# A change to a kernel

A Trainium2 kernel in raw Bass. Each change is traced through the code before it is run; then its result is given, and at the end why.

## The inputs

From the reference program:

~~~python
kernel_name = 'mk_macaron_d4_jaxref_r8_44bd70'
~~~

The reference program's inputs, by name, type and shape:

~~~text
L0_attn_x: float32 [4, 1024, 128]
L0_attn_w_qkv: float32 [384, 128]
L0_attn_b_qkv: float32 [384]
L0_attn_w_out: float32 [128, 128]
L0_attn_b_out: float32 [128]
L0_ffn_w1_w: float32 [512, 128]
L0_ffn_w1_s: float32 [512]
L0_ffn_w2_w: float32 [512, 128]
L0_ffn_w2_s: float32 [512]
L0_ffn_h1_w: float32 [512, 512]
L0_ffn_h1_s: float32 [512]
L0_ffn_h2_w: float32 [512, 512]
L0_ffn_h2_s: float32 [512]
L0_ffn_w3_w: float32 [128, 512]
L0_ffn_w3_s: float32 [128]
L1_attn_in_proj_w: float32 [512, 128]
L1_attn_conv_w: float32 [256, 1, 4]
L1_attn_conv_b: float32 [256]
L1_attn_x_proj_w: float32 [32, 256]
L1_attn_dt_proj_w: float32 [256, 256]
L1_attn_dt_proj_b: float32 [256]
L1_attn_out_proj_w: float32 [128, 256]
L1_attn_A_log: float32 [16]
L1_attn_D_param: float32 [256]
L1_ffn_gate_w: float32 [8, 128]
L1_ffn_gate_b: float32 [8]
L1_ffn_w1: float32 [8, 128, 128]
L1_ffn_b1: float32 [8, 128]
L1_ffn_w2: float32 [8, 128, 128]
L1_ffn_b2: float32 [8, 128]
L1_ffn_w3: float32 [8, 128, 128]
L1_ffn_b3: float32 [8, 128]
L2_attn_in_proj_w: float32 [256, 128]
L2_attn_conv_w: float32 [128, 2]
L2_attn_conv_b: float32 [128]
L2_attn_x_proj_w: float32 [96, 128]
L2_attn_dt_proj_w: float32 [128, 64]
L2_attn_dt_proj_b: float32 [128]
L2_attn_A_log: float32 [128, 16]
L2_attn_Dp: float32 [128]
L2_attn_out_proj_w: float32 [128, 128]
L2_attn_mnorm_g: float32 [128]
L2_attn_mnorm_b: float32 [128]
L2_attn_n1_g: float32 [128]
L2_attn_n1_b: float32 [128]
L2_attn_n2_g: float32 [128]
L2_attn_n2_b: float32 [128]
L2_attn_n3_g: float32 [128]
L2_attn_n3_b: float32 [128]
L2_attn_ffn_w1: float32 [512, 128]
L2_attn_ffn_w2: float32 [128, 512]
L2_attn_fe_w: float32 [128, 128]
L2_attn_fe_b: float32 [128]
L2_ffn_router_w: float32 [128, 8]
L2_ffn_w1: float32 [8, 128, 128]
L2_ffn_w2: float32 [8, 128, 128]
L2_ffn_shared_gate_up: float32 [128, 256]
L2_ffn_shared_down: float32 [128, 128]
L2_ffn_shared_gate_w: float32 [128, 1]
L3_attn_Wq: float32 [128, 128]
L3_attn_Wk: float32 [128, 128]
L3_attn_Wv: float32 [128, 128]
L3_attn_Wp: float32 [128, 128]
L3_attn_bp: float32 [128]
L3_attn_conv_w: float32 [128, 3]
L3_attn_conv_b: float32 [128]
L3_ffn_Wr: float32 [8, 128]
L3_ffn_br: float32 [8]
L3_ffn_W1: float32 [8, 512, 128]
L3_ffn_b1: float32 [8, 512]
L3_ffn_W2: float32 [8, 128, 512]
L3_ffn_b2: float32 [8, 128]
L3_ffn_gamma: float32 [128]
L3_ffn_beta: float32 [128]
~~~

## The kernel

This version passes the check below. Parts that the changes do not touch are left out, as marked.

~~~python
import concourse.bass as bass
from concourse import mybir
from collections import namedtuple
P = 128
T = 4096
NB, S = 4, 1024
C = 512
NC_ = T // C
TILE = 128
TPC = C // TILE
NH, HD = 16, 8
E8 = 8
# ... lines 13 to 31 left out
N3 = {"q": 0, "k": 128, "v": 256, "p": 384}
# ... lines 33 to 75 left out
Norm = namedtuple("Norm", "at key src ready pair dst free gain bias pace centred twin", defaults=(1.0, False, None))
# ... lines 77 to 90 left out
    out, before = {}, {}
# ... lines 92 to 94 left out
        before[place] = release
# ... lines 96 to 98 left out
    out, before = {}, {}
# ... lines 100 to 102 left out
        before[place] = release
    return out
def build(nc, x_t, w0, w1, w2, w3, n0, n1, n2, n3, rw, cols, rows, mats, rope, zero, out):
# ... lines 106 to 178 left out
    w3n = at("attn3_weights", [P, N3_COLS], F32, nat + 4 * (N1_COLS + N2_COLS))
    assert place[0] <= 229344, place[0]
    psum = nc.alloc_psum_tensor("banks", [P, 8, C], F32)
# ... lines 182 to 200 left out
    def col(name, i=0):
        return colv[:, COLS[name] + i:COLS[name] + i + 1]
    def chunk(c):
        return X[:, c * C:(c + 1) * C]
    ident = matf[:, 0:P]
# ... lines 206 to 208 left out
        for half in range(2):
# ... lines 210 to 217 left out
        eng.matmul(o, wh, hi, start=first, stop=False)
        eng.matmul(o, wl, hi, start=False, stop=False)
        return eng.matmul(o, wh, lo, start=False, stop=last)
    on_pe, on_act, on_dve, on_pool, on_sp = [], [], [], [], []
    x_ready = [lambda c=c: (x_in[c], 16 if c < 2 else 32) for c in range(NC_)]
    norms, xn_uses = [], []
# ... lines 224 to 233 left out
    def sp_setup(eng):
        yield 0.0
        eng.dma_start(chunk(0), x_t[:, 0:C]).then_inc(x_in[0], 16)
        eng.dma_start(matf[:, :], mats[:, 0:KEPT_MATS]).then_inc(s.mats_in, 16)
        eng.dma_start(colv[:, :], cols).then_inc(s.mats_in, 16)
        eng.dma_start(chunk(1), x_t[:, C:2 * C]).then_inc(x_in[1], 16)
# ... lines 240 to 242 left out
        for half in range(2):
# ... lines 244 to 246 left out
        for c in range(2, NC_):
            yield 16.0 + 8 * (c // 2)
            eng.dma_start(chunk(c), x_t[:, c * C:(c + 1) * C]).then_inc(x_in[c], 16)
# ... lines 250 to 258 left out
        eng.tensor_tensor(tanh_cols[:, 0:4], colv[:, COLS["s1"]:COLS["s1"] + 4], halves[:, :],
                          ALU.mult).then_inc(s.const_ready)
# ... lines 261 to 294 left out
        out, before = [], {}
# ... lines 296 to 305 left out
    def pe_norm_in(eng):
        for n, (m, (b, free)) in enumerate(zip(norms, norm_banks())):
# ... lines 308 to 316 left out
            for t in range(TPC):
                sl = slice(t * TILE, (t + 1) * TILE)
# ... lines 319 to 349 left out
    def dve_norm_flat(eng):
        for n, (m, (b, _)) in enumerate(zip(norms, norm_banks())):
# ... lines 352 to 358 left out
            for t in range(TPC):
                sl = slice(t * TILE, (t + 1) * TILE)
# ... lines 361 to 363 left out
    def act_norm_rows(eng):
        for n, (m, (b, _)) in enumerate(zip(norms, norm_banks())):
# ... lines 366 to 372 left out
            if m.twin:
                eng.wait_ge(*m.twin())
                for t in range(TPC):
                    sl = slice(t * TILE, (t + 1) * TILE)
                    eng.activation(flat_once[:, sl], psum[:, b, sl], ACT.Copy, scale=rstd[:, k, 1, t:t + 1])
            for t in range(TPC):
                sl, r = slice(t * TILE, (t + 1) * TILE), t + TPC if m.twin else t
                z = eng.activation(flat[:, k, sl], psum[:, b, sl], ACT.Copy, scale=rstd[:, k, 1, r:r + 1])
            z.then_inc(s.norm_rows)
    def pe_norm_back(eng):
        for n, (m, (b, _)) in enumerate(zip(norms, norm_banks())):
            yield m.at + 6.6 * m.pace
            eng.wait_ge(*norm_scaled(n))
            for t in range(TPC):
                sl = slice(t * TILE, (t + 1) * TILE)
# ... lines 388 to 433 left out
        for k, (when, before, dst, src) in enumerate(staged):
# ... lines 435 to 441 left out
        for k, (when, before, dst, src) in enumerate(staged):
# ... lines 443 to 481 left out
        begin = ffn_b[i] - (28.0 if i else 25.0) if i % NC_ == 0 else ffn_b[i] - FFN_US - 16.0
        norms.append(Norm(begin, key, lambda: chunk(c), x_ready[c], lambda: (s.ffn_gt, 4 * i + 4), None, None, None, None))
        x_ready[c] = lambda: (s.ffn_done, i + 1)
# ... lines 485 to 566 left out
        for i, begin in enumerate(ffn_b):
# ... lines 568 to 591 left out
    def act_ffn_hidden(eng):
        for i, begin in enumerate(ffn_b):
            for o in range(8):
# ... lines 595 to 599 left out
                if j == 64:
                    eng.wait_ge(s.found_out0, 64 * NB)
                    eng.wait_ge(s.found_out1, 64 * NB)
# ... lines 603 to 607 left out
        for i, begin in enumerate(ffn_b):
# ... lines 609 to 628 left out
    def dve_ffn_last(eng):
        for i in range(len(ffn_b)):
            yield ffn_last_at(i) + 3.0
            xs = chunk(i % NC_)
# ... lines 633 to 647 left out
    for half in range(2):
        for i in range(TPC * (half + 1)):
            q0 = max(0, i * TILE - half * C)
# ... lines 651 to 655 left out
    STEPS = [(*step[:6], GROUP_US * step[6] / us_, GROUP_US * step[7] / us_) for step in STEPS]
# ... lines 657 to 670 left out
    SEARCH = [(i, 0, 2, 0, (i + 1) * TILE) for i in range(2)] + \
# ... lines 672 to 688 left out
        begin = group_at[4 * b]
        for half in range(2):
# ... lines 691 to 726 left out
    def sp_attn_setup(eng):
        yield 60.0
        eng.dma_start(rope_t[:, :, :], rope).then_inc(s.at_in, 16)
        eng.dma_start(w0n[:, :], n0).then_inc(s.at_in, 16)
# ... lines 731 to 745 left out
    def pe_ring(eng):
        for n, (when, key) in enumerate(items):
# ... lines 748 to 768 left out
            elif kind == "search":
# ... lines 770 to 772 left out
                i, j0, per, k0, k1 = SEARCH[m]
                diag, width = k1 == (i + 1) * TILE, k1 - k0
                for j in range(per):
                    for side in range(2):
                        h = 2 * (j0 + j) + side
                        z = eng.matmul(ring_bank(n, side)[:, j * width:(j + 1) * width], q_of(g, h, i * TILE, (i + 1) * TILE),
                                       k_of(g, h, k0, k1), start=True, stop=not diag, tile_position=(64 * side, 0))
# ... lines 780 to 782 left out
            elif kind == "turn":
                g = key[1]
                eng.wait_ge(s.at_top, g + 1)
                z = eng.matmul(bank[0:32, 0:TILE], gr_t[:, 0, 256 * (g % 2):256 * (g % 2) + 32], ident, start=True, stop=True)
# ... lines 787 to 791 left out
    def dve_ring(eng):
        for n, (when, key) in enumerate(items):
# ... lines 794 to 797 left out
            if kind == "proj":
# ... lines 799 to 802 left out
                for table in range(2):
                    z = eng.scalar_tensor_tensor(out=turned(t, table), in0=ring_bank(n, table),
                                                 scalar=col(("bq", "bqs", "bk", "bks")[2 * side + table]),
                                                 in1=rope_t[:, table, half * C:half * C + C], op0=ALU.add, op1=ALU.mult)
                z.then_inc(s.ring_free)
            elif kind == "v":
# ... lines 809 to 814 left out
                for t in range(TPC):
                    v = eng.tensor_tensor(rows_v[:, t, :, 0:HD],
                                          bank[:, t * TILE:(t + 1) * TILE].rearrange("p (h c) -> p h c", c=HD),
                                          rowv[:, ROWS["bv"]:ROWS["bv"] + P].rearrange("p (h c) -> p h c", c=HD), ALU.add)
                v.then_inc(s.ring_free)
            elif kind == "search":
                _, g, m = key
                i, j0, per, k0, k1 = SEARCH[m]
                if m == 0 and g >= 2:
                    eng.wait_ge(s.shift_out, 16 * (g - 1))
                b0 = 1 + 2 * ring_slot[n]
                o = best_of(g)[:, :, i] if k0 == 0 else rest_of(g)[:, :, i - 4]
                eng.tensor_reduce(o.rearrange("p (n s) -> p s n", s=2)[:, :, j0:j0 + per],
                                  psum[:, b0:b0 + 2, 0:per * (k1 - k0)].rearrange("p s (n c) -> p s n c", n=per), AX.X,
# ... lines 829 to 832 left out
            elif kind == "turn":
                eng.tensor_scalar(low_of(key[1]), bank[0:32, 0:TILE], -1.0, None, ALU.mult).then_inc(s.ring_free)
            else:
                xs = chunk(2 * key[1] + key[2])
                eng.scalar_tensor_tensor(out=xs, in0=bank, scalar=col("bo"), in1=xs, op0=ALU.add,
                                         op1=ALU.add).then_inc(s.ring_free)
    def turns():
        for b in range(NB):
# ... lines 841 to 843 left out
    def pool_turned(eng):
        for t, b, half, side, when in turns():
            t0, t1 = turned(t, 0), turned(t, 1)
            yield when + 3.4
            eng.wait_ge(s.ring_free, ring_no["proj", b, half, side] + 1)
            eng.tensor_tensor(t0, t0, t1, ALU.add).then_inc(s.at_full)
            yield when + 6.0
            eng.wait_ge(s.at_hi, t + 1)
            eng.tensor_tensor(t1, t0, parts_t[:, t % 2, 0, :], ALU.subtract).then_inc(s.at_rest)
            yield when + 9.0
            eng.wait_ge(s.at_mid, t + 1)
            eng.tensor_tensor(parts_t[:, t % 2, 2, :], t1, parts_t[:, t % 2, 1, :], ALU.subtract).then_inc(s.at_parts)
    def act_turned(eng):
        for t, b, half, side, when in turns():
# ... lines 858 to 866 left out
        for t, b, half, side, when in turns():
# ... lines 868 to 872 left out
    def sp_stacks(eng):
        for g in range(GROUPS):
# ... lines 875 to 882 left out
            for h in range(2):
                for side, order in ((0, Q_PART), (1, K_PART)):
                    for n, part in enumerate(order):
                        at_ = 64 * h + HD * n
                        src = parts_d[b, side, part].rearrange("(j h d) t -> h d j t", h=2, d=HD)[h, :, 2 * (g % 4):2 * (g % 4) + 2]
                        dst = qs_t[at_:at_ + HD, k, :, :] if side == 0 else ks_t[at_:at_ + HD, k, h:4:2, :]
# ... lines 889 to 905 left out
    def units():
        for g in range(GROUPS):
            for n, (half, i, q0, diag, u0, count, _, _) in enumerate(STEPS):
# ... lines 909 to 921 left out
        bank = min(score_used, key=score_used.get)
# ... lines 923 to 932 left out
    def pe_scores(eng):
        for u, g, when, n, of in units():
            half, i, q0, diag = STEPS[n][:4]
            width = C - q0
# ... lines 937 to 941 left out
            elif score_at[u] == 0:
                eng.wait_ge(*normed(("at", NC_ - 1)))
            elif score_at[u] in (3, 4):
# ... lines 945 to 948 left out
            bank, cols_ = psum[:, score_at[u], :], slice(half * C + q0, half * C + C)
# ... lines 950 to 958 left out
    def act_exp(eng):
        for u, g, when, n, of in units():
# ... lines 961 to 969 left out
            eng.activation(weight_tile(u)[:, 0:width], psum[:, score_at[u], 0:width], ACT.Exp,
                           scale=HD ** -0.5).then_inc(s.at_exp)
    diag_units = [u0 + k for half, i, q0, diag, u0, count, _, _ in STEPS if diag for k in range(count)]
# ... lines 973 to 983 left out
    def pe_rows(eng):
        for g in range(GROUPS):
            for n, (half, i, q0, diag, u0, count, _, _) in enumerate(STEPS):
# ... lines 987 to 998 left out
                per, width = 4 // count, C - q0
                for k in range(4):
                    c9 = 9 * (4 * (g % 4) + k)
                    y = eng.matmul(psum[32 * k:32 * k + 32, 7, q0:C], v_of(g // 4)[:, i, c9:c9 + 32],
# ... lines 1003 to 1005 left out
    def act_found(eng):
        for g in range(GROUPS):
            for half in range(2):
# ... lines 1009 to 1012 left out
                elif g == 0 and half == 0:
                    eng.wait_ge(s.ffn_w3, NC_)
                eng.activation(found(g % 4, half), psum[:, 7, :], ACT.Copy).then_inc(s.at_acc)
    def sp_found(eng):
        for g in range(GROUPS):
            for half in range(2):
# ... lines 1019 to 1027 left out
                eng.dma_start(den_t, found_d[b, half, :, HD, :].rearrange("h (j c) -> h j c", c=64)).then_inc(s.den_in, 16)
# ... lines 1029 to 1032 left out
                eng.dma_start(num_t, found_d[b, half, :, 0:HD, :]).then_inc(s.num_in, 16)
# ... lines 1034 to 1038 left out
                eng.dma_start(recs_t, rec_d[b, half][:, None, :].broadcast_to([NH, HD, C])).then_inc(s.rec_in, 16)
    def halves_of_batches():
        for b in range(NB):
# ... lines 1042 to 1066 left out
    for c in range(NC_):
        x_ready[c] = lambda c=c: (s.ring_free, ring_no["out", c // 2, c % 2] + 1)
# ... lines 1069 to 1090 left out
    def pe_bias(eng):
# ... lines 1092 to 1094 left out
        for e in range(E8):
            z = eng.matmul(psum[:, 1, e:e + 1], w1k[:, e, :], col("l1b2", e), start=True, stop=True)
# ... lines 1097 to 1099 left out
        eng.matmul(psum[0:E8, 1, P:2 * P], bias1[:, 0, :], ident, start=True, stop=True).then_inc(s.bias_turn)
# ... lines 1101 to 1112 left out
    def sp_native(eng):
# ... lines 1114 to 1116 left out
        eng.dma_start(w1n[:, :], n1).then_inc(s.nat_in, 16)
        eng.dma_start(w2n[:, :], n2).then_inc(s.nat_in, 16)
        eng.dma_start(w3n[:, :], n3).then_inc(s.nat_in, 16)
# ... lines 1120 to 1153 left out
    def pe_gates(eng):
        base = 0
        for n, (when, kind, key) in enumerate(gated):
# ... lines 1157 to 1168 left out
            for t in range(TPC):
                sl, o0 = slice(t * TILE, (t + 1) * TILE), 2 * ne * t
                eng.matmul(psum[:, gate_bank(n), o0:o0 + 2 * ne], hi[:, sl], routerr[:, w:w + 2 * ne], start=True, stop=False)
                z = eng.matmul(psum[:, gate_bank(n), o0:o0 + ne + ne % 2], lo[:, sl], routerr[:, w:w + ne + ne % 2], start=False, stop=True)
# ... lines 1173 to 1176 left out
            eng.matmul(psum[0:TPC * ne, gate_bank(n), 0:TILE], gate_out_tile(n, kind), ident, start=True, stop=True).then_inc(s.gate_turn)
# ... lines 1178 to 1195 left out
    def dve_gates(eng):
        step, pows = 0, 0
        for n, (when, kind, key) in enumerate(gated):
# ... lines 1199 to 1279 left out
            elif kind == "l2":
# ... lines 1281 to 1350 left out
    def plan_moe(key, kind, c, begin, xp_release, keep=None, pace=1.0):
        at_ = begin - 22.0 - NORM_US * pace
        norms.append(Norm(at_, key, lambda: chunk(c), x_ready[c], xp_release, None, None, None, None, pace))
# ... lines 1354 to 1365 left out
    def plan_moe1(begin):
        for c in range(NC_):
# ... lines 1368 to 1374 left out
            x_ready[c] = lambda cc=cc: (s.m1_done, cc + 1)
    def m1_items(after):
        for cc, begin in enumerate(m1_at):
# ... lines 1378 to 1380 left out
        for cc, begin in enumerate(m1_at):
# ... lines 1382 to 1404 left out
    def act_m1_first(eng):
        for k, cc, e, when in m1_items(1.2):
# ... lines 1407 to 1413 left out
            eng.activation(p1_of(k)[0], psum[:, 2 + k % 2, :], ACT.Relu, bias=col("l1b1", e))
            eng.activation(h1_of(k), psum[:, 2 + k % 2, :], ACT.Relu, bias=col("l1b1", e)).then_inc(s.m1_h1)
# ... lines 1416 to 1459 left out
    def dve_m1_x(eng):
        for cc, begin in enumerate(m1_at):
            yield begin + M1_US * (E8 - 1) + 11.0
            xs = chunk(cc % NC_)
            eng.wait_ge(s.m1_z3, E8 * (cc + 1))
            eng.tensor_tensor(xs, psum[:, 6, :], xs, ALU.add).then_inc(s.m1_done)
# ... lines 1466 to 1470 left out
    ACROSS = (0, 2, 4, 6, 1, 3, 5, 7)
# ... lines 1472 to 1474 left out
    def numbered(names):
        return {name: n + 1 for n, name in enumerate(names.split())}
    MA_PE = numbered("in0 in1 gate0 gate1 dt0 dt1 bc bs bg out")
    MA_ACT = numbered("tail0 tail1 silu0 sz0 silu1 sz1 abs0 abs1 exp0 exp1 ln0 ln1 bt g")
    MA_DVE = numbered("conv0 conv1 m0 m1 m0a dt0 m1a dt1 ct gm y0a y0 y1a y1 x")
# ... lines 1480 to 1485 left out
    for i, c in enumerate(ACROSS):
        norms.append(Norm(ma_at[i] - 15.0, ("ma", i), lambda c=c: chunk(c), x_ready[c], None, None, None, None, None, 1.25))
        xn_uses.append((ma_at[i] - 15.0, ("ma", i), lambda i=i: ma_pe(i, "gate1")))
        x_ready[c] = lambda i=i: ma_dve(i, "x")
    def ma_tile(i, name):
        return wa_t[:, 8 * (i % MA_LANES) + ("xc0", "xc1", "sz0", "sz1", "a0", "m0", "a1", "m1").index(name), :]
# ... lines 1492 to 1497 left out
    for bank, uses in MA_BANKS.items():
# ... lines 1499 to 1501 left out
        before = ma_bank[i, name][1]
# ... lines 1503 to 1516 left out
    def act_ma_front(eng, chunks):
        for i in chunks:
# ... lines 1519 to 1523 left out
            for blk in range(2):
# ... lines 1525 to 1527 left out
                eng.activation(t, t, ACT.Silu, bias=col("m1cb", blk)).then_inc(ma_act(i, f"silu{blk}")[0])
# ... lines 1529 to 1533 left out
    def dve_ma_conv(eng, chunks):
        for i in chunks:
            count = 6 * i
            c = ACROSS[i]
            for blk in range(2):
# ... lines 1539 to 1545 left out
                eng.tensor_scalar(t, v, col("m1conv", 6 + blk), None, ALU.mult).then_inc(s.ma_conv)
                count += 1
                for d in range(1, 4):
                    w = col("m1conv", 2 * (3 - d) + blk)
# ... lines 1550 to 1562 left out
    def pe_ma_back(eng, chunks):
        for i in chunks:
# ... lines 1565 to 1589 left out
            eng.matmul(psum[:, 3, :], ones[0:16, :], ma_tile(i, "a1")[0:16, :], start=True, stop=True).then_inc(ma_pe(i, "bg")[0])
# ... lines 1591 to 1597 left out
    def act_ma_back(eng, chunks):
        for i in chunks:
            a0, a1 = ma_tile(i, "a0"), ma_tile(i, "a1")
            yield ma_at[i] + 16.0
            eng.wait_ge(*ma_pe(i, "dt0"))
            eng.activation(a0, psum[:, 4, :], ACT.Abs, bias=col("m1dtb", 0)).then_inc(ma_act(i, "abs0")[0])
            yield ma_at[i] + 18.2
            eng.wait_ge(*ma_pe(i, "dt1"))
            eng.activation(a1, psum[:, 5, :], ACT.Abs, bias=col("m1dtb", 1)).then_inc(ma_act(i, "abs1")[0])
            for o, a in enumerate((a0, a1)):
# ... lines 1608 to 1610 left out
            for o, a in enumerate((a0, a1)):
# ... lines 1612 to 1617 left out
            eng.activation(a0[0:16, :], psum[0:16, 6, :], ACT.Copy).then_inc(ma_act(i, "bt")[0])
            yield ma_at[i] + 37.2
            eng.wait_ge(*ma_pe(i, "bg"))
            eng.activation(a0, psum[:, 3, :], ACT.Copy).then_inc(ma_act(i, "g")[0])
    def dve_ma_back(eng, chunks):
        for i in chunks:
            a, m = (ma_tile(i, "a0"), ma_tile(i, "a1")), (ma_tile(i, "m0"), ma_tile(i, "m1"))
            xc, sz = (ma_tile(i, "xc0"), ma_tile(i, "xc1")), (ma_tile(i, "sz0"), ma_tile(i, "sz1"))
            for o in range(2):
                yield ma_at[i] + 17.5 + 2.3 * o
                eng.wait_ge(*ma_act(i, f"abs{o}"))
                eng.tensor_scalar(m[o], psum[:, 4 + o, :], col("m1dtb", o), 0.0, ALU.add, ALU.max).then_inc(ma_dve(i, f"m{o}")[0])
# ... lines 1630 to 1644 left out
            for k in range(2):
                yield ma_at[i] + 40.3 + 2.2 * k
                eng.wait_ge(*ma_dve(i, "gm"))
                eng.scalar_tensor_tensor(out=xc[k], in0=xc[k], scalar=col("m1D", k), in1=g, op0=ALU.mult,
# ... lines 1649 to 1653 left out
            xs = chunk(ACROSS[i])
            eng.wait_ge(*ma_pe(i, "out"))
            eng.tensor_tensor(xs, psum[:, 5, :], xs, ALU.add).then_inc(ma_dve(i, "x")[0])
# ... lines 1657 to 1664 left out
    def plan_moe2(begin):
        for c in range(NC_):
# ... lines 1667 to 1669 left out
            for e in range(9):
                u = 9 * cc + e
                assert len(spread) == m2_u(u)
                spread.append((m2_at[cc] + M2_US * e + (2.6 if e < 8 else 4.6), ("m2", cc), e, (s.m2_z2, u + 1)))
            x_ready[c] = lambda cc=cc: (s.m2_done, cc + 1)
    def m2_items(after, shared=0.0):
        for cc, begin in enumerate(m2_at):
            for e in range(9):
                yield 9 * cc + e, cc, e, begin + M2_US * e + after + (shared if e == 8 else 0.0)
    def pe_m2_first(eng):
        for k, cc, e, when in m2_items(0.0):
# ... lines 1681 to 1688 left out
            elif k == 72:
                eng.wait_ge(s.m2_h, 72)
                eng.wait_ge(*mb_dve(7, "yd"))
            elif k == 73:
                eng.wait_ge(s.m2_up, 8)
                eng.wait_ge(s.st_h, NS * NC_)
            elif e == 1:
                eng.wait_ge(s.m2_up, cc)
            elif e == 0:
# ... lines 1698 to 1741 left out
    def pe_m2_second(eng):
        for k, cc, e, when in m2_items(5.0, 1.0):
# ... lines 1744 to 1749 left out
            eng.matmul(psum[:, m2_acc(cc)[0], :], w2k[:, e, :], gt_of(m2_u(k)), start=e == 0, stop=e == 8).then_inc(s.m2_z2)
    def dve_m2_x(eng):
        for cc, begin in enumerate(m2_at):
            yield begin + M2_US * 8 + 7.6
            xs = chunk(cc % NC_)
            eng.wait_ge(s.m2_z2, 9 * (cc + 1))
            eng.tensor_tensor(xs, psum[:, m2_acc(cc)[0], :], xs, ALU.add).then_inc(s.m2_done)
# ... lines 1757 to 1765 left out
    MB_PE = numbered("s x z d bc dt out f0 f1 f2 f3 g fe")
    MB_ACT = numbered("sc tail cv silu sz d cr b0 abs m b1 exp ln b2 oc h0 h1 h2 h3")
    MB_DVE = numbered("conv r0 r1 dl u yd addf fb")
# ... lines 1769 to 1802 left out
    MISC = (("s", 12.0, "act", "sc"), ("x", 16.0, "dve", "conv"), ("z", 17.5, "act", "sz"), ("d", 25.0, "act", "d"),
            ("bc", 28.5, "dve", "r0"), ("dt", 30.5, "act", "m"), ("out", 99.7, "act", "oc"), ("f0", 139.0, "act", "h0"),
# ... lines 1805 to 1808 left out
        for name, after, who, step in MISC:
# ... lines 1810 to 1816 left out
    for i, c in enumerate(ACROSS):
        t0 = mb_at[i]
        norms.append(Norm(t0, ("h", i), lambda c=c: chunk(c), x_ready[c], None, None, None, col("n1g"), col("n1b"), PACE, True,
                          (lambda i=i: mb_pe(i - 1, "s")) if i else (lambda: (s.m1_z2, 128))))
        xn_uses.append((t0, ("h", i), lambda i=i: mb_pe(i, "z")))
        norms.append(Norm(t0 + 106.0, ("m", i), lambda i=i: sz_of(i), lambda i=i: mb_act(i, "oc"), None, None, None,
                          col("mg"), col("mb"), PACE, True))
        xn_uses.append((t0 + 106.0, ("m", i), lambda i=i: (s.mb_addm, i + 1)))
        norms.append(Norm(t0 + 124.0, ("f", i), lambda i=i: src_of(i), lambda i=i: (s.mb_addm, i + 1), None, None, None,
                          col("n2g"), col("n2b"), PACE, True))
        xn_uses.append((t0 + 124.0, ("f", i), lambda i=i: mb_pe(i, "g")))
        norms.append(Norm(t0 + 163.0, ("e", i), lambda i=i: src_of(i), lambda i=i: mb_dve(i, "addf"), None, None, None,
                          col("n3g"), col("n3b"), PACE, True))
        xn_uses.append((t0 + 163.0, ("e", i), lambda i=i: mb_pe(i, "fe")))
        x_ready[c] = lambda i=i: (s.mb_x, i + 1)
    def pe_mb(eng, chunks):
        for i in chunks:
            for name, after, _, _ in MISC:
# ... lines 1835 to 1841 left out
                if name == "s":
                    eng.wait_ge(*norm_scaled(norm_no["h", i]))
                    for t in range(TPC):
                        sl = slice(t * TILE, (t + 1) * TILE)
                        z = eng.transpose(bank[:, sl], flat_once[:, sl], ident)
                elif name == "x":
                    eng.wait_ge(*normed(("h", i)))
                    z = eng.matmul(bank, w2n[:, 0:P], xn(("h", i)), start=True, stop=True)
                elif name == "z":
                    z = eng.matmul(bank, w2n[:, P:2 * P], xn(("h", i)), start=True, stop=True)
                elif name == "d":
                    eng.wait_ge(*mb_act(i, "silu"))
                    z = eng.matmul(bank[0:64, :], w2n[:, N2["xdt"]:N2["xdt"] + 64], xc_of(i), start=True, stop=True)
                elif name == "bc":
                    z = eng.matmul(bank[0:96, :], w2n[:, N2["xbc"]:N2["xbc"] + 96], xc_of(i), start=True, stop=True)
                elif name == "dt":
                    eng.wait_ge(*mb_act(i, "d"))
                    z = eng.matmul(bank, w2n[0:64, N2["dt"]:N2["dt"] + P], d64, start=True, stop=True)
                elif name == "out":
                    eng.wait_ge(s.mb_yz, i + 1)
                    z = eng.matmul(bank, w2n[:, N2["o"]:N2["o"] + P], xc_of(i), start=True, stop=True)
                elif name == "g":
# ... lines 1864 to 1868 left out
                elif name == "fe":
# ... lines 1870 to 1877 left out
    def act_mb(eng, chunks):
        for i in chunks:
# ... lines 1880 to 1893 left out
            eng.activation(xc_of(i), misc_bank(i, "x"), ACT.Copy, scale=col("m2conv", 1)).then_inc(sem)
            yield t0 + 22.5
            eng.wait_ge(*mb_dve(i, "conv"))
            eng.activation(xc_of(i), xc_of(i), ACT.Silu, bias=col("m2cb")).then_inc(sem)
# ... lines 1898 to 1916 left out
            eng.activation(u_of(i), misc_bank(i, "dt"), ACT.Abs, bias=col("m2dtb")).then_inc(sem)
            if i >= 2:
                eng.wait_ge(s.st_da, NS * (i - 1))
            eng.activation(dl_of(i), misc_bank(i, "dt"), ACT.Relu, bias=col("m2dtb")).then_inc(sem)
            yield t0 + 36.0
            eng.wait_ge(*mb_dve(i, "r0"))
# ... lines 1923 to 1931 left out
            eng.wait_ge(*mb_dve(i, "r1"))
# ... lines 1933 to 1942 left out
    def dve_mb(eng, chunks):
        for i in chunks:
# ... lines 1945 to 1949 left out
            taken = eng.scalar_tensor_tensor(out=xc[:, 1:C], in0=v[:, 0:C - 1], scalar=col("m2conv", 0), in1=xc[:, 1:C],
                                             op0=ALU.mult, op1=ALU.add)
            if c % 2:
                eng.wait_ge(*mb_act(ACROSS.index(c - 1), "tail"))
                taken = eng.scalar_tensor_tensor(out=xc[:, 0:1], in0=tails[:, c - 1, 0, 3:4], scalar=col("m2conv", 0),
# ... lines 1955 to 1957 left out
            eng.wait_ge(*mb_act(i, "b0"))
            if i:
                eng.wait_ge(*mb_act(i - 1, "b2"))
            eng.tensor_tensor(rest_t[0:96, :], misc_bank(i, "bc")[0:96, :], bcb[0:96, :], ALU.subtract).then_inc(sem)
            yield t0 + 38.5
            eng.wait_ge(*mb_act(i, "b1"))
# ... lines 1964 to 1972 left out
            eng.scalar_tensor_tensor(out=xc, in0=xc, scalar=col("m2D"), in1=psum[:, 2, :], op0=ALU.mult,
# ... lines 1974 to 1979 left out
            eng.scalar_tensor_tensor(out=src, in0=misc_bank(i, "fe"), scalar=col("feb"), in1=src, op0=ALU.add,
                                     op1=ALU.add).then_inc(sem)
    def pool_mb(eng, chunks):
        for i in chunks:
# ... lines 1984 to 1992 left out
            eng.tensor_tensor(chunk(c), chunk(c), src, ALU.add).then_inc(s.mb_x)
# ... lines 1994 to 2010 left out
    def pe_state_zb(eng):
        for q, i, n, when in state_items(-3.2):
# ... lines 2013 to 2015 left out
            elif q == 1:
                eng.wait_ge(s.gate_step, M2_FIRST_GATES)
            elif q == 2:
# ... lines 2019 to 2021 left out
            if n == 0:
                eng.wait_ge(*mb_act(i, "b2"))
# ... lines 2024 to 2073 left out
    def pe_state_sum(eng):
        for q, i, n, when in state_items(6.8):
# ... lines 2076 to 2084 left out
            eng.matmul(psum[:, 2, :], ident, cc_of(q), start=n == 1, stop=n == NS - 1).then_inc(s.st_acc)
    def pe_fold(eng):
# ... lines 2087 to 2089 left out
        for o in range(4):
            w = N2["f1"] + o * P
            z = eng.transpose(psum[:, 6, o * P:(o + 1) * P], w2n[:, w:w + P], ident)
# ... lines 2093 to 2119 left out
    def plan_moe3(begin):
        for c in range(NC_):
            cc = len(m3_at)
            t0 = begin + M3_CHUNK * c
            m3_at.append(t0)
            plan_moe(("m3", cc), "l3", c, t0, lambda cc=cc: (s.m3_z1, 4 * E8 * (cc + 1)), lambda cc=cc: (s.m3_done, cc + 1))
            for e in range(E8):
                assert len(spread) == m3_u(E8 * cc + e)
                u = E8 * cc + e
                spread.append((t0 + 4 * M3_US * (e + 1) + 5.1, ("m3", cc), e, (s.moe_add, u + 1)))
            norms.append(Norm(t0 + 54.0, ("y", cc), lambda cc=cc: xn(("m3", cc)),
                              lambda cc=cc: (s.moe_add, E8 * (cc + 1)), None, lambda cc=cc: xn(("m3", cc)), None,
                              col("l3g"), col("l3be")))
            x_ready[c] = lambda cc=cc: (s.m3_done, cc + 1)
    def m3_blocks(after):
        for cc, begin in enumerate(m3_at):
# ... lines 2136 to 2142 left out
        return main[:, 12 + j % 4, :]
    def pe_m3_first(eng):
        for j, cc, e, f, when in m3_blocks(0.0):
            yield when
            if e == 0 and f == 0:
                eng.wait_ge(*paired(("m3", cc)))
            if cc == 0 and f == 0:
                eng.wait_ge(s.wl_lo, w3_base + 2 * (e + 1))
            if j == 0:
                eng.wait_ge(s.m2_h, 144)
            elif j == 1:
                eng.wait_ge(s.m2_up, 16)
            else:
                eng.wait_ge(s.m3_h, j - 1)
# ... lines 2157 to 2163 stand in the diff
        for j, cc, e, f, when in m3_blocks(1.2):
            yield when
            eng.wait_ge(s.m3_z1, j + 1)
            if j >= 6:
                eng.wait_ge(s.m3_z2, j - 5)
            else:
                eng.wait_ge(s.m2_z2, 144)
            if j >= 4:
                eng.wait_ge(s.m3_lo, j - 3)
            bias = col("l3b1", 4 * e + f)
            eng.activation(pair_3(j)[0], psum[:, 2 + j % 2, :], ACT.Relu, bias=bias)
            eng.activation(h3_of(j), psum[:, 2 + j % 2, :], ACT.Relu, bias=bias).then_inc(s.m3_h)
    def dve_m3_lo(eng):
        for j, cc, e, f, when in m3_blocks(2.9):
# ... lines 2178 to 2181 left out
    def pe_m3_second(eng):
        for j, cc, e, f, when in m3_blocks(4.2):
# ... lines 2184 to 2187 left out
            elif f == 0 and k == 1:
                eng.wait_ge(s.m2_done, 15)
            elif f == 0:
                eng.wait_ge(s.moe_wt, k - 1)
            if k in (64, 65) and f == 0:
                eng.wait_ge(*la_dve(3, "dm1" if k == 64 else "x1"))
# ... lines 2194 to 2196 left out
    def dve_m3_weighed(eng):
        for j, cc, e, f, when in m3_blocks(5.1):
            if f == 3:
# ... lines 2200 to 2204 left out
                eng.scalar_tensor_tensor(out=gt_of(u), in0=psum[:, 4 + k % 2, :], scalar=col("l3b2", e), in1=gt_of(u),
# ... lines 2206 to 2211 left out
                eng.wait_ge(s.moe_wt, k + 1)
                if k:
                    eng.wait_ge(s.moe_add, k)
                eng.tensor_tensor(total, total, gt_of(m3_u(k)), ALU.add).then_inc(s.moe_add)
    def dve_m3_x(eng):
        for cc, begin in enumerate(m3_at):
            yield begin + 54.0 + NORM_US
            xs = chunk(cc % NC_)
            eng.wait_ge(*normed(("y", cc)))
            eng.scalar_tensor_tensor(out=xs, in0=xn(("m3", cc)), scalar=0.5, in1=xs, op0=ALU.mult,
                                     op1=ALU.add).then_inc(s.m3_done)
    on_pe += [pe_m3_first, pe_m3_second]
    on_act += [act_m3]
# ... lines 2225 to 2236 stand in the diff
        return (s.la_act0, s.la_act1)[b % 2], len(LA_ACT) * (b // 2) + LA_ACT[name]
    def la_dve(b, name):
        return (s.la_dve0, s.la_dve1)[b % 2], len(LA_DVE) * (b // 2) + LA_DVE[name]
    def la_tile(b, name):
        if name[0] == "q":
            return nat_t[:, 2 * (b % 2) + int(name[1]), :]
        return wb_t[:, 9 * (b % 2) + ("x0", "x1", "k0", "k1", "l0", "l1").index(name), :]
    LA_V = P + 4
    la_wide = [wb_t[:, 9 * k + 6:9 * k + 9, :].rearrange("p n c -> p (n c)") for k in range(2)]
    def la_values(b, t):
        return la_wide[b % 2][:, LA_V * t:LA_V * t + P + 1]
    def la_state(b, c0, c1):
        return la_wide[b % 2][:, LA_V * 8 + c0:LA_V * 8 + c1]
    def la_rec(b, half):
# ... lines 2251 to 2263 stand in the diff
        eng.wait_ge(s.m2_done, 16)
        for k in range(2):
            eng.memset(la_wide[k][:, 0:LA_V * 8], 1.0).then_inc(s.la_ones)
    def pe_la(eng, batches):
        for b in batches:
            t0 = la_at[b]
            for half in range(2):
                x, k = la_tile(b, f"x{half}"), la_tile(b, f"k{half}")
                begin = t0 + 6.8 * half
                yield begin
                eng.wait_ge(*normed(("la", 2 * b + half)))
                if half:
                    eng.wait_ge(*la_dve(b, "kp0"))
                elif b:
                    eng.wait_ge(*la_dve(b - 1, "kp1"))
                else:
                    eng.wait_ge(s.m3_h, 256)
                for t in range(TPC):
                    z = eng.matmul(psum[:, 2, t * TILE:(t + 1) * TILE], x[:, t * TILE:(t + 1) * TILE],
                                   w3n[:, N3["k"]:N3["k"] + P], start=True, stop=True)
                z.then_inc(la_pe(b, "k0")[0])
                yield begin + 1.2
# ... lines 2286 to 2292 stand in the diff
                z.then_inc(la_pe(b, "v0")[0])
                yield begin + 2.4
                if half:
                    eng.wait_ge(*la_dve(b, "qp0"))
                elif b:
                    eng.wait_ge(*la_dve(b - 1, "qp1"))
                eng.matmul(psum[:, 6, :], w3n[:, N3["q"]:N3["q"] + P], x, start=True, stop=True).then_inc(la_pe(b, "q0")[0])
                yield begin + 5.2
                eng.wait_ge(*la_dve(b, f"kp{half}"))
                eng.wait_ge(*la_act(b, f"vc{half}"))
                if half == 0:
                    if b:
                        eng.wait_ge(*la_dve(b - 1, "dm1"))
                    else:
                        eng.wait_ge(s.moe_wt, 64)
                        eng.wait_ge(s.la_ones, 2)
                for t in range(TPC):
                    z = eng.matmul(psum[:, 4, 0:P + 1], k[:, t * TILE:(t + 1) * TILE], la_values(b, TPC * half + t),
# ... lines 2311 to 2339 stand in the diff
            for half in range(2):
                begin = la_at[b] + 6.8 * half
                done = la_act(b, "c0")[0]
                for n, name in enumerate("kq"):
                    tile, bank = la_tile(b, f"{name}{half}"), psum[:, (2, 6)[n], :]
                    yield begin + (1.3, 3.6)[n]
                    eng.wait_ge(*la_pe(b, f"{name}{half}"))
                    eng.activation(tile, bank, ACT.Relu, scale=-1.0).then_inc(done)
                    yield begin + (2.0, 4.3)[n]
                    eng.wait_ge(*la_act(b, f"{name}r{half}"))
                    eng.activation(tile, tile, ACT.Exp, scale=-1.0).then_inc(done)
                    if n == 0:
                        yield begin + 2.7
                        eng.wait_ge(*la_pe(b, f"v{half}"))
# ... lines 2354 to 2356 left out
                        eng.activation(to[:, :, 0:P], psum[:, 3, :].rearrange("p (t c) -> p t c", c=P), ACT.Copy).then_inc(done)
                yield begin + 5.0
                eng.activation(la_tile(b, f"l{half}"), la_tile(b, f"x{half}"), ACT.Identity, scale=col("c3w", 1),
                               bias=col("c3b")).then_inc(done)
    def dve_la(eng, batches):
        for b in batches:
            done = la_dve(b, "x0")[0]
            for half in range(2):
                x, loc, other = la_tile(b, f"x{half}"), la_tile(b, f"l{half}"), la_tile(b, f"x{1 - half}")
                begin = la_at[b] + 6.8 * half
                for n, name in enumerate("kq"):
                    tile, bank = la_tile(b, f"{name}{half}"), psum[:, (2, 6)[n], :]
                    yield begin + (2.9, 5.1)[n]
                    eng.wait_ge(*la_act(b, f"{name}e{half}"))
                    eng.scalar_tensor_tensor(out=tile, in0=bank, scalar=0.0, in1=tile, op0=ALU.max, op1=ALU.add).then_inc(done)
                n = "ab"[half]
                yield begin + 5.9
                eng.wait_ge(*la_act(b, f"c{half}"))
                eng.wait_ge(*normed(("la", 2 * b + 1)))
                eng.scalar_tensor_tensor(out=loc[:, 1:C], in0=x[:, 0:C - 1], scalar=col("c3w", 0), in1=loc[:, 1:C],
                                         op0=ALU.mult, op1=ALU.add).then_inc(done)
                eng.wait_ge(*la_dve(b, n + "0"))
                eng.scalar_tensor_tensor(out=loc[:, 0:C - 1], in0=x[:, 1:C], scalar=col("c3w", 2), in1=loc[:, 0:C - 1],
                                         op0=ALU.mult, op1=ALU.add).then_inc(done)
                eng.wait_ge(*la_dve(b, n + "1"))
                j, o, w = (0, C - 1, 0) if half else (C - 1, 0, 2)
                eng.scalar_tensor_tensor(out=loc[:, j:j + 1], in0=other[:, o:o + 1], scalar=col("c3w", w),
                                         in1=loc[:, j:j + 1], op0=ALU.mult, op1=ALU.add).then_inc(done)
            yield la_at[b] + 13.4
            eng.wait_ge(*la_pe(b, "kv1"))
# ... lines 2387 to 2410 stand in the diff
    on_pe += la_parts(pe_la)
# ... lines 2412 to 2418 stand in the diff
    pairs = [m for m in norms if m.pair]
    pair_no.update({m.key: k for k, m in enumerate(pairs)})
    xp_at.update(ring_of([(m.at, m.key, m.pair) for m in pairs],
                         lambda i, key: (2, 0, 1)[key[1] % 3] if key[0] == "m2" else i % 2))
    def sp_out(eng):
        yield 1e6
        for c in range(NC_):
            eng.wait_ge(*x_ready[c]())
            eng.dma_start(out[:, c * C:(c + 1) * C], chunk(c)).then_inc(s.out_done, 16)
        eng.wait_ge(s.out_done, 16 * NC_)
    on_sp.append(sp_out)
    with nc.Block() as block:
        @block.sync
# ... lines 2432 to 2445 left out
def kernel(**inputs):
# ... lines 2447 to 2463 left out
    packed = {
# ... lines 2465 to 2471 left out
        "n0": side(lhs(wq), lhs(wq[swap]), lhs(wk), lhs(wk[swap]), lhs(wv), lhs(g["L0_attn_w_out"])),
        "n1": side(lhs(g["L1_attn_in_proj_w"]), lhs(g["L1_attn_dt_proj_w"]), lhs(g["L1_attn_x_proj_w"]),
# ... lines 2474 to 2481 left out
    cols = {"s1": g["L0_ffn_w1_s"], "s2": g["L0_ffn_w2_s"], "h1s": g["L0_ffn_h1_s"], "h2s": g["L0_ffn_h2_s"],
# ... lines 2483 to 2489 left out
            "feb": g["L2_attn_fe_b"], "c3w": g["L3_attn_conv_w"].T, "c3b": g["L3_attn_conv_b"], "bp": g["L3_attn_bp"],
# ... lines 2491 to 2498 left out
    packed["mats"] = side((i == j).astype(f), (i // HD == j // HD).astype(f), num.astype(f), den.astype(f),
                          ((i == j) - f(1 / P)).astype(f), np.where(j > i, f(NEG), f(0)), np.where(j < i, f(NEG), f(0)),
                          ((i % 32 == np.arange(32)) & (i < 96)).astype(f))
    dims = np.arange(0, HD, 2, dtype=f)
    inv = (f(1) / f(10000.0) ** (dims / f(HD))).astype(f)
    ang = np.arange(S, dtype=f)[:, None] * inv[None, :]
    feat = np.arange(P)
    cos, sin = np.cos(ang).astype(f)[:, feat % HD // 2].T, np.sin(ang).astype(f)[:, feat % HD // 2].T
# ... lines 2507 to 2518 left out
    return np.ascontiguousarray(r.results[0]["out_x"].T).reshape(NB, S, P)
~~~

## The check

Each version is built for the chip and then run in the instruction-level simulator with its race detector on. The run must end, and the outputs must be finite and agree with the reference within bounds. A version can fail by a data race, a semaphore race, a deadlock, NaN or inf, wrong values, a read of memory that it has not written, or a refusal by the build. The simulator fills memory that was never written with NaN and refuses most reads of bytes that still belong to an earlier tile.

## Change 1, to the kernel above

~~~diff
--- before.py
+++ after.py
@@ -2157,7 +2157,7 @@
             if j == 256:
                 eng.wait_ge(*la_dve(3, "kp1"))
             if j == 257:
-                eng.wait_ge(*la_act(3, "vc1"))
+                eng.wait_ge(*la_dve(3, "x0"))
             hi, lo = pair_of(("m3", cc))
             split_mm(eng, psum[:, 2 + j % 2, :], parts(w3r[:, e, :, :], f * P), hi, lo, True, True).then_inc(s.m3_z1)
     def act_m3(eng):
@@ -2225,12 +2225,12 @@
     on_dve += [dve_m3_lo, dve_m3_weighed, dve_m3_x]
     on_pool += [pool_m3_add]
     plan_moe3(m2_at[-1] + M2_CHUNK + 2.0)
-    LA_US = 24.0
+    LA_US = 22.0
     T_LA = m3_at[-1] + M3_CHUNK + 1.0
     la_at = [T_LA + LA_US * b for b in range(NB)]
-    LA_PE = numbered("k0 v0 q0 kv0 k1 v1 q1 kv1 n0 t0 p0 n1 t1 p1")
+    LA_PE = numbered("k0 v0 q0 kv0 k1 v1 q1 kv1 n0 n1 t0 t1 p0 p1")
     LA_ACT = numbered("kr0 ke0 vc0 qr0 qe0 c0 kr1 ke1 vc1 qr1 qe1 c1")
-    LA_DVE = numbered("kp0 qp0 a0 a1 a2 kp1 qp1 b0 b1 b2 mk mk2 dm0 dr0 r0 s0 x0 dm1 dr1 r1 s1 x1")
+    LA_DVE = numbered("kp0 qp0 a0 a1 a2 kp1 qp1 b0 b1 b2 mk mk2 dm0 dr0 r0 dm1 dr1 r1 s0 x0 s1 x1")
     def la_pe(b, name):
         return (s.la_pe0, s.la_pe1)[b % 2], len(LA_PE) * (b // 2) + LA_PE[name]
     def la_act(b, name):
@@ -2251,13 +2251,15 @@
         return la_state(b, 160 + 64 * half, 224 + 64 * half)
     def la_den(half):
         return psum[:, 4, 256 + 64 * half:320 + 64 * half]
+    def la_out(half):
+        return psum[:, (3, 5)[half], :]
     heads_16 = heads[:, 0:P:HD]
     for b in range(NB):
         for half in range(2):
             c = 2 * b + half
-            norms.append(Norm(la_at[b] - 26.0 + 9.0 * half, ("la", c), lambda c=c: chunk(c), x_ready[c], None,
+            norms.append(Norm(la_at[b] - 29.0 + 10.0 * half, ("la", c), lambda c=c: chunk(c), x_ready[c], None,
                               lambda b=b, half=half: la_tile(b, f"x{half}"),
-                              (lambda b=b: la_dve(b - 2, "x1")) if b >= 2 else (lambda: (s.m2_z2, 144)), None, None))
+                              (lambda b=b: la_dve(b - 2, "x1")) if b >= 2 else (lambda: (s.m2_z2, 144)), None, None, 1.5))
             x_ready[c] = lambda b=b, half=half: la_dve(b, f"x{half}")
     def pool_la_ones(eng):
         yield T_LA - 60.0
@@ -2286,7 +2288,7 @@
                 if half:
                     eng.wait_ge(*la_act(b, "vc0"))
                 elif b:
-                    eng.wait_ge(*la_act(b - 1, "vc1"))
+                    eng.wait_ge(*la_dve(b - 1, "x0"))
                 for t in range(TPC):
                     z = eng.matmul(psum[:, 3, t * TILE:(t + 1) * TILE], x[:, t * TILE:(t + 1) * TILE],
                                    w3n[:, N3["v"]:N3["v"] + P], start=True, stop=True)
@@ -2311,29 +2313,30 @@
                                    start=half == 0 and t == 0, stop=half == 1 and t == TPC - 1)
                 z.then_inc(la_pe(b, "kv0")[0])
             for half in range(2):
-                q, rows_ = la_tile(b, f"q{half}"), la_tile(b, f"k{half}")
-                begin = t0 + 14.2 + 8.3 * half
-                yield begin
-                if half:
-                    eng.wait_ge(*la_dve(b, "x0"))
-                else:
+                q = la_tile(b, f"q{half}")
+                yield t0 + 14.2 + 1.6 * half
+                if half == 0:
                     eng.wait_ge(*la_dve(b, "mk2"))
-                    if b:
-                        eng.wait_ge(*la_dve(b - 1, "x1"))
+                    eng.wait_ge(*la_act(b, "vc1"))
+                elif b:
+                    eng.wait_ge(*la_dve(b - 1, "x1"))
                 for t in range(TPC):
                     sl = slice(t * TILE, (t + 1) * TILE)
                     eng.matmul(la_den(half)[:, NH * t:NH * (t + 1)], q[:, sl], la_state(b, P, P + NH), start=True, stop=True)
-                    z = eng.matmul(psum[:, 5, sl], q[:, sl], la_state(b, 0, P), start=True, stop=True)
+                    z = eng.matmul(la_out(half)[:, sl], q[:, sl], la_state(b, 0, P), start=True, stop=True)
                 z.then_inc(la_pe(b, "n0")[0])
-                yield begin + 3.8
+            for half in range(2):
+                rows_ = la_tile(b, f"k{half}")
+                yield t0 + 18.2 + 1.8 * half
                 eng.wait_ge(*la_dve(b, f"r{half}"))
                 for t in range(TPC):
                     sl = slice(t * TILE, (t + 1) * TILE)
-                    z = eng.transpose(psum[:, 5, sl], rows_[:, sl], ident)
+                    z = eng.transpose(la_out(half)[:, sl], rows_[:, sl], ident)
                 z.then_inc(la_pe(b, "t0")[0])
-                yield begin + 6.3
+            for half in range(2):
+                yield t0 + 20.7 + 1.8 * half
                 eng.wait_ge(*la_dve(b, f"s{half}"))
-                eng.matmul(psum[:, 5, :], w3n[:, N3["p"]:N3["p"] + P], la_tile(b, f"l{half}"), start=True,
+                eng.matmul(la_out(half), w3n[:, N3["p"]:N3["p"] + P], la_tile(b, f"l{half}"), start=True,
                            stop=True).then_inc(la_pe(b, "p0")[0])
     def act_la(eng, batches):
         for b in batches:
@@ -2387,24 +2390,25 @@
             eng.tensor_tensor(la_state(b, 0, P), psum[:, 4, 0:P], heads, ALU.mult).then_inc(done)
             eng.tensor_scalar(la_state(b, P, P + NH), heads_16, psum[:, 4, P:P + 1], None, ALU.mult).then_inc(done)
             for half in range(2):
-                rows_, loc, rec = la_tile(b, f"k{half}"), la_tile(b, f"l{half}"), la_rec(b, half)
-                begin = la_at[b] + 14.2 + 8.3 * half
-                yield begin + 1.4
+                rows_, rec = la_tile(b, f"k{half}"), la_rec(b, half)
+                yield la_at[b] + 15.6 + 1.8 * half
                 eng.wait_ge(*la_pe(b, f"n{half}"))
                 eng.tensor_scalar(rec, la_den(half), 1e-6, None, ALU.max).then_inc(done)
                 eng.wait_ge(*la_dve(b, f"dm{half}"))
                 eng.reciprocal(rec, rec).then_inc(done)
                 eng.wait_ge(*la_dve(b, f"dr{half}"))
                 eng.tensor_tensor(rows_.rearrange("p (n d) -> p n d", d=HD),
-                                  psum[:, 5, :].rearrange("p (n d) -> p n d", d=HD),
+                                  la_out(half).rearrange("p (n d) -> p n d", d=HD),
                                   rec[:, :, None].broadcast_to([P, 64, HD]), ALU.mult).then_inc(done)
-                yield begin + 5.0
+            for half in range(2):
+                loc = la_tile(b, f"l{half}")
+                yield la_at[b] + 19.4 + 2.2 * half
                 eng.wait_ge(*la_pe(b, f"t{half}"))
-                eng.tensor_tensor(loc, psum[:, 5, :], loc, ALU.add).then_inc(done)
-                yield begin + 7.4
+                eng.tensor_tensor(loc, la_out(half), loc, ALU.add).then_inc(done)
+                yield la_at[b] + 21.5 + 2.2 * half
+                xs = chunk(2 * b + half)
                 eng.wait_ge(*la_pe(b, f"p{half}"))
-                xs = chunk(2 * b + half)
-                eng.scalar_tensor_tensor(out=xs, in0=psum[:, 5, :], scalar=col("bp"), in1=xs, op0=ALU.add,
+                eng.scalar_tensor_tensor(out=xs, in0=la_out(half), scalar=col("bp"), in1=xs, op0=ALU.add,
                                          op1=ALU.add).then_inc(done)
     def la_parts(part):
         return [lambda eng, k=k: part(eng, range(k, NB, 2)) for k in range(2)]
@@ -2412,7 +2416,7 @@
     on_act += la_parts(act_la)
     on_dve += la_parts(dve_la)
     on_pool.append(pool_la_ones)
-    plan_moe3(la_at[-1] + 20.0)
+    plan_moe3(la_at[-1] + 16.0)
     norms.sort(key=lambda m: m.at)
     norm_no.update({m.key: n for n, m in enumerate(norms)})
     xn_at.update(ring(xn_uses, range(3)))
~~~

### Trace

1. The hunks in order.
   - `pe_m3_first`, j == 257: the wait changes from `la_act(3, "vc1")` to `la_dve(3, "x0")`. It guards PSUM bank 3.
   - `LA_US` goes from 24 to 22, and `LA_PE` and `LA_DVE` are reordered. This touches the counts of `la_pe0/1` and `la_dve0/1`.
   - `la_out(half)` is new: bank 3 for half 0, bank 5 for half 1.
   - The "la" norms start at -29 and -19 with pace 1.5, where they had -26 and -17 with pace 1.0.
   - `pe_la`: v0 of b > 0 waits on `x0` of b-1. The n, t and p stages become three loops over halves.
   - `dve_la`: dm/dr/r runs for both halves, then s/x. Banks come from `la_out`.
   - The second `plan_moe3` begins at `la_at[-1] + 16.0`, where it had +20.0.

2. Do the names still match the increments? PE issues k0 v0 q0 kv0 k1 v1 q1 kv1, then n0 n1, t0 t1, p0 p1. That is 14 names, in list order. DVE issues kp0 qp0 a0 a1 a2 kp1 qp1 b0 b1 b2 mk mk2, then dm0 dr0 r0 dm1 dr1 r1, then s0 x0 s1 x1. That is 22 names, also in list order. For b=2, `x0` is 22+20=42 on `la_dve0`, and the increment with that rank is the half-0 `scalar_tensor_tensor`. The counts agree.

3. Does bank 3 have a clean handover inside a batch? v1 writes bank 3, ACT copies it out at `vc1`, and n0 now has `eng.wait_ge(*la_act(b, "vc1"))` before writing `la_out(0)`. Then r0 reads it on DVE, and t0 waits on `r0`. s0 reads, p0 waits on `s0`, and x0 reads. For b+1, v0 waits on `la_dve(b, "x0")`. Each write follows a completion of the last read, so bank 3 is ordered.

4. Bank 5: n1 of b waits on `la_dve(b - 1, "x1")`, the last reader in the previous batch. For b=0 the n1 branch has no wait of its own. Is the m3 use of bank 5 closed by then? The m3 second stage at k=63 writes psum 4+63%2 = bank 5. Its reader raises `moe_wt` to 64, and kv0 of b=0 waits on `s.moe_wt, 64` earlier on the same PE queue. This closes as well.

5. Bank 4 holds the state in columns 0..128 and the denominators at 256..383. n0 waits on `mk2`, so the state has been read before the den matmuls with start=True clear bits. n1 writes den(1) at 320..383 in bank 4. DVE may be in dm0 then, reading den(0) in bank 4. What orders n1 against dm0? For b=0, n1 has no wait, and dm0 waits only on n0. PE writes bank 4 while VectorE reads bank 4 over the same 128 partitions. The Trainium skill's PSUM page names any two engines on one bank and quadrant at once as a collision, even at different columns. The columns are disjoint, so the bytes do not overlap. For b > 0 the wait on x1 of b-1 does not order it against dm0 of b either. This is an unordered bank access, possible on a schedule where DVE starts dm0 before n1 ends. It stays a candidate, provided the run gets that far and the checker counts banks.

6. Cross-queue order inside a batch, by nominal yields relative to `la_at[b]`.
   - PE: n0 14.2, n1 15.8, t0 18.2, t1 20.0, p0 20.7, p1 22.5.
   - DVE: dm0 15.6, dm1 17.4, s0 19.4, x0 21.5, s1 21.6, x1 23.7.
   - PE of b+1: k0 at 22.0, v0 at 23.2. v0 needs x0 of b, which needs p0 at 20.7, issued earlier.

   No cycle appears between batches.

7. The norms for b=2: they begin at T_LA+44-29 = T_LA+15, and `pe_norm_back` comes at +6.6*1.5, so T_LA+24.9. `free` is x1 of b=0, nominally at T_LA+23.7, with p1 at 22.5. Even a wait placed in the back stage would follow them. The line that does the free wait is left out. Nothing here points to a cycle.

8. Now the tail, b=3, where `la_at[3]` = L. `plan_moe3(la_at[-1] + 16.0)` sets block j=256 at L+16.0. Block j=257 is one `M3_US` later. How large is `M3_US`? The `spread` line puts expert e at `t0 + 4 * M3_US * (e + 1) + 5.1`, while norm ("y", cc) begins at `t0 + 54.0` and is ready at `s.moe_add, E8 * (cc + 1)`. Fitting expert 7 before 54 needs 32*M3_US + 5.1 below about 54, so M3_US is about 1.5. j=257 therefore stands near L+17.5.

9. At j == 257 PE executes `eng.wait_ge(*la_dve(3, "x0"))`. b=3 uses `la_dve1` with value 22+20 = 42. The x0 increment follows `eng.wait_ge(*la_pe(b, f"p{half}"))`, hence p0. p0 is a PE instruction at L+20.7, and before it come t0 at L+18.2 and t1 at L+20.0. In nominal order the PE stream is n1 (L+15.8), j=256 (L+16.0), j=257 (L+17.5), t0 (L+18.2), t1, p0. So PE stands at a semaphore that only its own later p0 can release.

10. Could the old wait have done the same? It was on `vc1`, issued by ACT at L+6.8+2.7 = L+9.5, against j=257 then near L+21.5. It never depended on a late PE step. The later guards hold: k=64 in `pe_m3_second` at about L+20.2 waits on `dm1` (DVE L+17.4, PE n1 L+15.8), and k=65 near L+26.3 waits on `x1`, with p1 at L+22.5. Only j=257 is out of place.

11. Does the merge really follow nominal times? The block code is left out. Every part yields a time, `sp_out` yields 1e6 to come last, and two generators of `la_parts` interleave on one queue, which is consistent with a merge by yielded time. A wait holds its in-order instruction stream, and the skill's hang page lists unsatisfiable semaphore waits as a cause. With M3_US of 1.5, j=257 would have to slip by more than 3 us to fall behind p0.

12. Weighing: counts and the bank 3 and bank 5 handovers close. The n1/dm0 sharing of bank 4 is possible but depends on timing and on the checker's granularity. The j=257 wait is a self-wait of PE through DVE x0 and PE p0, certain on every schedule once streams are merged by nominal time. The forecast is that the run stops with PE waiting on `la_dve1`.

Verdict before the run: it deadlocks (chance of passing: 9 in 100).

### Result

The version failed with a data race.

~~~text
PsumBankConflict: PSUM bank conflict (core 0): DVE READ(banks) and the earlier PE WRITE(banks) both use PSUM bank 4, partitions 0-31, and nothing orders them: the earlier instruction is PE instruction #10470 and engine DVE is only synchronized with PE instructions through #10459.
Prior Instruction I-17353 :  PE Matmult out=[dt.float32@banks_set+2416:[[4096, 128], [1, 16]]] in=[dt.float32@attn3_tiles_96_set+4256:[[10752, 128], [1, 16]], dt.float32@spare_nat_97_set+896:[[3584, 128], [1, 128]]] start_tensor_calc=True stop_tensor_calc=True tile_size=(128, 128) tile_position=(0, 0) 
Current Instruction I-36921 : DVE TensorScalarPtr wait:S[la_pe0]>=9 out=[dt.float32@attn3_tiles_96_set+4288:[[10752, 128], [1, 64]]] in=[dt.float32@banks_set+2304:[[4096, 128], [1, 64]], 0.000001] op0=AluOpType.max reverse0=False op1=AluOpType.bypass reverse1=False apply_transpose=False is_tensor_scalar_addr=False is_scalar_tensor_tensor=False is_tensor_tensor_scan=False negate_second_output=False  update:S[la_dve0]++1
~~~

## Trying a fix

Step 5: column 2416 is den(1) in bank 4, PE #10470 in n1; DVE's dm0, `wait:S[la_pe0]>=9`, is synchronized only through #10459. n1 must wait on dm0. Steps 9 and 10: j=257 likely self-blocks at +16.0; +20.0 likely puts it after p0, keeping the x0 guard.

~~~diff
--- before.py
+++ after.py
@@ -2319,6 +2319,8 @@
                     eng.wait_ge(*la_dve(b, "mk2"))
                     eng.wait_ge(*la_act(b, "vc1"))
-                elif b:
-                    eng.wait_ge(*la_dve(b - 1, "x1"))
+                else:
+                    if b:
+                        eng.wait_ge(*la_dve(b - 1, "x1"))
+                    eng.wait_ge(*la_dve(b, "dm0"))
                 for t in range(TPC):
                     sl = slice(t * TILE, (t + 1) * TILE)
@@ -2417,5 +2419,5 @@
     on_dve += la_parts(dve_la)
     on_pool.append(pool_la_ones)
-    plan_moe3(la_at[-1] + 16.0)
+    plan_moe3(la_at[-1] + 20.0)
     norms.sort(key=lambda m: m.at)
     norm_no.update({m.key: n for n, m in enumerate(norms)})
~~~

dm0's own wait is only on n0, so n1 waiting on it likely makes no cycle, and dm1 still follows n1. At +20.0, j=257 should follow p0 at 20.7 for any M3_US above 0.7. p1 at 22.5 then needs s1, which needs only t1. The risk left is in the unprinted merge and norm stages, where pace 1.5 and the closer batches may misplace a wait. Chance of passing: 77 in 100.

The patched version passed the check.

The run confirms that the patched version is ordered and ends, in the simulator only, not on a chip. The dm0 wait cures the race; it gives up any overlap of n1 with dm0, though the bank 5 matmuls could go before it. +20.0 takes back part of the change; no run tested it alone, and the deadlock that the try expects at +16.0 rests on left-out lines. "which needs only t1" is false: s1 also stands behind x0 on DVE.

## Why change 1 failed

The deciding rule is the Trainium skill's, on its PSUM page: two engines may not use one bank and quadrant at once, even at different columns. The check asks for an order between them.

In the passing kernel `eng.wait_ge(*la_dve(b, "x0"))` stood before half 1's matmuls and protected these lines, because dm0 precedes x0 on DVE. The wait on x1 of b-1 cannot replace it in later batches, since dm0 of b comes after it.

On a chip, harm comes when the two accesses overlap: a collision error and mostly wrong data in the read. An overlap is likely, as both follow n0, but the failing version was not run on a chip.

The trace in hindsight. Step 12 went wrong. Step 5 had the exact pair, yet step 12 called it "possible but depends on timing and on the checker's granularity" and put the j=257 wait first. The check counts a missing order and names bank conflicts, so no lucky overlap was needed. The printed times gave the order too: dm0 of batch 0 stands at T_LA + 15.6, while j=257 cannot stand before T_LA + 66 + 16.0, and with the inferred M3_US stands near T_LA + 66 + 17.5, about 68 us later. The race is met first.

"certain on every schedule once streams are merged by nominal time" was also too strong, since M3_US was only inferred (about 1.5) and the merge is left out. The self-wait through x0 and p0 of batch 3 is likely, but no run showed it. The patched version keeps the x0 wait and moves the second `plan_moe3` back to +20.0, so its pass does not show whether +16.0 would have deadlocked.

To carry over. When a change issues a second half's matmuls before the first half has been read, check that every bank they write, small side outputs such as `la_den` included, is ordered, directly or through other waits, after any first-half reader of that bank on another engine, or, where the columns are disjoint, before it. Rank faults by when they are met, and treat two engines' unordered accesses to one bank and quadrant as met by the check at their first trip.
